# A change to a kernel

A Trainium2 kernel in raw Bass. Each change is traced through the code before it is run; then its result is given, and at the end why.

## The inputs

From the reference program:

~~~python
kernel_name = 'mk_seq_postln_d1_jaxref_r8_73ab13'
~~~

The reference program's inputs, by name, type and shape:

~~~text
L0_attn_x: float32 [2, 1024, 256]
L0_attn_qkv: float32 [256, 768]
L0_attn_o_proj: float32 [256, 256]
L0_attn_gamma: float32 [256]
L0_attn_beta: float32 [256]
L0_ffn_wq: float32 [256, 2048]
L0_ffn_bq: float32 [2048]
L0_ffn_wk: float32 [256, 2048]
L0_ffn_bk: float32 [2048]
L0_ffn_wv: float32 [256, 2048]
L0_ffn_bv: float32 [2048]
L0_ffn_wo: float32 [2048, 256]
L0_ffn_bo: float32 [256]
L0_ffn_ln1_w: float32 [256]
L0_ffn_ln1_b: float32 [256]
L0_ffn_ln2_w: float32 [256]
L0_ffn_ln2_b: float32 [256]
L0_ffn_w_gate: float32 [256, 4]
L0_ffn_we1: float32 [4, 256, 256]
L0_ffn_be1: float32 [4, 256]
L0_ffn_we2: float32 [4, 256, 256]
L0_ffn_be2: float32 [4, 256]
~~~

## The kernel

This version passes the check below. Parts that the changes do not touch are left out, as marked.

~~~python
from contextlib import ExitStack
import numpy as np
import concourse.bass as bass
from concourse import mybir
F32 = mybir.dt.float32
F32R = mybir.dt.float32r
BF16 = mybir.dt.bfloat16
ALU = mybir.AluOpType
ACT = mybir.ActivationFunctionType
AX = mybir.AxisListType
P = 128
BATCH, T, D = 2, 1024, 256
NT = T // P
KD = D // P
HEADS, HD = 16, 128
PAIRS = HEADS // 2
EXPERTS, INNER = 4, 256
EPS = 1e-5
CH = 512
NC = T // CH
TC = CH // P
# ... lines 22 to 27 left out
LAST = UNITS - 1
# ... lines 29 to 54 left out
    def __init__(self, sem, order, step=1):
        self.sem, self.step, self.signalled = sem, step, 0
        self.place = {key: n for n, key in enumerate(order)}
    def at(self, *key):
        return (self.place[key] + 1) * self.step
    def up(self, *key):
        assert self.place[key] == self.signalled, key
        self.signalled += 1
        return self.step
class Steps:
    def __init__(self, sem):
        self.sem, self.n = sem, 0
# ... lines 67 to 69 left out
def build(nc, A):
    with ExitStack() as ctx:
        def sb(name, shape, dt=F32):
            return ctx.enter_context(nc.sbuf_tensor(name, shape, dt))
        def sem(name):
            return ctx.enter_context(nc.semaphore(name))
        def event(name, order, step=1):
            return Event(sem(name), list(order), step)
# ... lines 78 to 81 left out
        ident = sb("ident", [P, P])
# ... lines 83 to 91 left out
        ln_b = vec[:, 6:12].rearrange("p (m k) -> p m k", k=KD)
# ... lines 93 to 98 stand in the diff
        bv_hi = sb("bv_hi", [P, D], F32R)
# ... lines 100 to 117 left out
        work = sb("work", [P, 7, CH])
        qb, qs, qc = work[:, 0:2, :], work[:, 2:4, :], work[:, 4:7, :]
# ... lines 120 to 125 stand in the diff
        wqk_hi = sb("wqk_hi", [P, 2, 2, KD, HD], F32R)
# ... lines 127 to 132 left out
        hf = sb("hf", [P, KD, CH])
# ... lines 134 to 142 left out
        logit = sb("logit", [P, NT, EXPERTS])
# ... lines 144 to 166 left out
        chunks = [(b, c) for b in range(BATCH) for c in range(NC)]
# ... lines 168 to 177 left out
        moe_ld = sem("moe_ld")
# ... lines 179 to 200 left out
        ln_f = event("ln_f", ln_tiles)
# ... lines 202 to 231 left out
        rope_done = event("rope_done", heads4)
# ... lines 233 to 246 left out
        o_lo = event("o_lo", outs2)
        rinv_done = event("rinv_done", [(u, c) for u in range(UNITS) for c in range(NC)])
        wo_mm = event("wo_mm", outs4)
        acc_done = event("acc_done", first4 + outs4)
# ... lines 251 to 256 stand in the diff
        gate_in = event("gate_in", [(b, n) for b in range(BATCH) for n in range(2)])
# ... lines 258 to 260 left out
        gelu_done = event("gelu_done", mids)
# ... lines 262 to 303 left out
        def tiles_of(c):
            return slice(TC * c, TC * (c + 1))
# ... lines 306 to 323 left out
        def m_bank(*use):
            return ps_m[:, shared[use] % 2, :]
# ... lines 326 to 331 left out
            return (2 + g // 4, g % 4) if g >= 0 else None
# ... lines 333 to 339 stand in the diff
                    kind, *key = list(shared)[n - 2]
# ... lines 341 to 370 left out
            def fold_product(m):
# ... lines 372 to 379 left out
            def half_transpose(g):
# ... lines 381 to 391 left out
            def ln_transpose(job, c):
# ... lines 393 to 402 left out
            def await_hT(job, c):
                ready = hT_event(job)
                pe.wait_ge(ready.sem, ready.at(job, c, KD - 1))
            def hT(b, k, cols):
                return hT_hi[:, b, k, cols], hT_lo[:, b, k, cols]
            def project_half(x, g):
# ... lines 409 to 420 left out
            def project_q(u, x):
# ... lines 422 to 443 left out
            def project_v(s, g):
# ... lines 445 to 498 left out
            def first_outputs(u, c, g):
# ... lines 500 to 525 left out
            def out_project(u, c, g):
                h = half_of(u)
                out = take_bank("wo", u, c, g)
                if g == 0:
                    pe.wait_ge(o_lo.sem, o_lo.at(u, c))
# ... lines 531 to 537 left out
            def bias_row():
                out = take_bank("bob")
# ... lines 540 to 554 stand in the diff
                if e == 0:
                    await_hT(4 + b, c)
# ... lines 557 to 565 left out
            def expert_out(b, u):
# ... lines 567 to 590 left out
                    last.then_inc(out_mm.sem, out_mm.up(b, n))
# ... lines 592 to 627 stand in the diff
                ln_transpose(1, 0)
                scores(0, 6)
                transposes(0, 5)
                ln_transpose(1, 1)
                scores(0, 7)
                project_q(1, 0)
# ... lines 634 to 652 stand in the diff
                transposes(1, 3)
# ... lines 654 to 661 stand in the diff
                scores(1, 7)
                project_q(2, 1)
                project_q(2, 2)
                transposes(1, 5)
                project_v(2, 0)
# ... lines 667 to 689 stand in the diff
                scores(2, 6)
# ... lines 691 to 696 left out
                project_v(3, 0)
                transposes(2, 6)
                scores(3, 0)
# ... lines 700 to 708 stand in the diff
                v_next = values_of(u) + 1
# ... lines 710 to 737 left out
            def ends():
# ... lines 739 to 786 left out
                ln_transpose(4, 0)
                transposes(LAST - 1, 7)
# ... lines 789 to 811 stand in the diff
                out_project(LAST, 0, 1)
# ... lines 813 to 821 left out
                expert_in(0, 2)
                expert_in(0, 3)
# ... lines 824 to 836 stand in the diff
                expert_out(0, 6)
                expert_in(1, 1)
# ... lines 839 to 858 left out
        def _(act):
            def load_weights():
                act.dma_start(vec[:, :], A["vectors"]).then_inc(vec_ld, 16)
            def double(b, c):
                act.wait_ge(rows_dve.sem, rows_dve.at(b, c, TC - 1))
                x = flat(acc[:, b, tiles_of(c), :])
                act.activation(x, x, ACT.Copy, scale=2.0).then_inc(doubled.sem, doubled.up(b, c))
# ... lines 866 to 871 stand in the diff
                               scale=S1_SCALE if m == 3 else 1.0).then_inc(fold_hi[m], 1)
            def half_affine(g):
# ... lines 874 to 876 left out
                for k in range(KD):
# ... lines 878 to 888 left out
                    else:
                        ins.then_inc(ln_f.sem, ln_f.up(0, 0, k))
            def ln_affine(job, c):
                m, b = LN_VECTORS[job], job % 2
                for k in range(KD):
                    act.wait_ge(ln_mm.sem, ln_mm.at(job, c, k))
                    n = ln_f.place[job, c, k] - KD
                    if n >= 0:
# ... lines 897 to 904 stand in the diff
                                       scale=ln_w[:, m, k:k + 1])
                    act.activation(hf[:, k, :], src, ACT.Identity, bias=ln_b[:, m, k:k + 1],
                                   scale=ln_w[:, m, k:k + 1]).then_inc(ln_f.sem, ln_f.up(job, c, k))
# ... lines 908 to 910 left out
            def ln_rows(job, c):
                b = job % 2
                before = (job, 0) if c else (job - 1, 1)
                act.wait_ge(ln_mm.sem, ln_mm.at(*before, KD - 1))
# ... lines 915 to 951 left out
            def high_first(u, x):
                j, c = QK_JC[x]
                act.wait_ge(qk_mm.sem, qk_mm.at(u, x))
                act.activation(qk_hi[:, u, j, c * CH:(c + 1) * CH], q_bank(u, x),
                               ACT.Copy).then_inc(first_hi.sem, first_hi.up(u, x))
            def add_bias(u, x):
# ... lines 958 to 962 left out
                before = q_before(u, x, 2)
# ... lines 964 to 967 left out
            def high_qk(u, x):
                j, c = QK_JC[x]
                act.wait_ge(rope_done.sem, rope_done.at(u, x))
                act.activation(qk_hi[:, u % 2, j, c * CH:(c + 1) * CH], qc[:, ring3(u, x), :],
                               ACT.Copy).then_inc(qk_hi_done.sem, qk_hi_done.up(u, x))
            def high_values(s, g):
                act.wait_ge(v_mm.sem, v_mm.at(s, g))
                act.activation(flat(v_hi[:, s % 2, 2 * g:2 * g + 2, :]), m_bank("v", s, g),
                               ACT.Copy).then_inc(v_hi_done.sem, v_hi_done.up(s, g))
            def high_qk_weights(p, h):
                act.wait_ge(wqk_ld.sem, wqk_ld.at(p, h))
                if p:
                    act.wait_ge(qk_mm.sem, qk_mm.at(unit_of(p - 1, 1, h), 3))
                act.activation(wqk_hi[:, h].rearrange("p j k n -> p (j k n)"), wst[:, 0, :], ACT.Copy,
                               scale=ROOT_SCALE).then_inc(wqk_hi_done.sem, wqk_hi_done.up(p, h))
# ... lines 983 to 987 left out
            def high_o_weights(p, h):
# ... lines 989 to 994 left out
            def exponent(u, i):
# ... lines 996 to 998 left out
                elif u:
                    before = (u - 1, i) if i < 4 else (u - 1, i + 2)
# ... lines 1001 to 1010 left out
            def high_o(u, c):
                act.wait_ge(pv_mm.sem, pv_mm.at(u, c))
                if (u < 4 or u >= LAST - 2) and (u, c) != (2, 0):
                    before = (u, 0) if c else (u - 1, 1)
                    act.wait_ge(wo_mm.sem, wo_mm.at(*before, 1))
                act.activation(oT_hi[:, :], m_bank("pv", u, c), ACT.Copy).then_inc(o_hi.sem, o_hi.up(u, c))
            def high_expert(m, e):
# ... lines 1018 to 1023 left out
                act.activation(we_dst(m, e, 0), wst[:, e % 2, :], ACT.Copy).then_inc(we_hi.sem, we_hi.up(m, e))
            def gelu_mid(b, n):
# ... lines 1026 to 1028 left out
                else:
                    act.wait_ge(rope_done.sem, rope_done.at(LAST, 3))
                act.activation(gelu[:, n % 2, :], m_bank("mid", b, n), ACT.Gelu,
                               bias=be1[:, n // 2 % EXPERTS, n % 2:n % 2 + 1]).then_inc(gelu_done.sem, gelu_done.up(b, n))
            def high_mid(b, n):
                u = n // 2
                act.wait_ge(gelu_done.sem, gelu_done.at(b, n))
# ... lines 1036 to 1041 left out
                act.activation(mid_part(0, u, n % 2), gelu[:, n % 2, :],
                               ACT.Copy).then_inc(mid_hi_done.sem, mid_hi_done.up(b, n))
            def gate_exps(b, n):
                act.wait_ge(gate_in.sem, gate_in.at(b, n))
                if n == 0:
                    act.activation(prob4[:, :, :], logit[:, :, :], ACT.Exp).then_inc(gate_exp.sem, gate_exp.up(b, 0))
                else:
                    act.activation(e21[:, :, :], g1[:, :, :], ACT.Exp).then_inc(gate_exp.sem, gate_exp.up(b, 1))
            def start():
# ... lines 1051 to 1055 left out
                high_first(0, 0)
                high_first(0, 1)
# ... lines 1058 to 1074 stand in the diff
                double(0, 1)
# ... lines 1076 to 1153 stand in the diff
                exponent(2, 7)
                add_bias(3, 3)
                high_values(3, 0)
# ... lines 1157 to 1171 stand in the diff
                v_next = values_of(u) + 1
# ... lines 1173 to 1210 left out
            def ends():
                exponent(LAST - 2, 4)
                add_bias(LAST - 1, 0)
                high_p(LAST - 2, 2)
# ... lines 1215 to 1220 stand in the diff
                high_qk(LAST - 1, 0)
                add_bias(LAST - 1, 2)
# ... lines 1223 to 1266 left out
                high_qk(LAST, 2)
# ... lines 1268 to 1279 stand in the diff
                high_o(LAST, 0)
# ... lines 1281 to 1289 stand in the diff
                gelu_mid(0, 1)
# ... lines 1291 to 1296 stand in the diff
                ln_rows(5, 0)
                high_o(LAST, 1)
# ... lines 1299 to 1309 left out
                gelu_mid(0, 9)
# ... lines 1311 to 1321 stand in the diff
# ... lines 1322 to 1371 left out
        def _(dve):
# ... lines 1373 to 1419 left out
            def scale_vectors():
                dve.wait_ge(vec_ld, 16)
                dve.tensor_scalar(flat(bqk[:, :, :]), vec[:, VEC_ROWS - 2 * HEADS:VEC_ROWS], ROOT_SCALE, None,
                                  ALU.mult).then_inc(bqk_done, 1)
            def ln_stats(job, c):
# ... lines 1425 to 1474 left out
            def ln_apply(job, c):
# ... lines 1476 to 1485 left out
                else:
                    if job or c:
                        before = (job, 0) if c else (job - 1, 1)
# ... lines 1489 to 1498 left out
            def low_first(u, x):
                j, c = QK_JC[x]
                cols = slice(c * CH, (c + 1) * CH)
                dve.wait_ge(first_hi.sem, first_hi.at(u, x))
                dve.tensor_tensor(qk_lo[:, u, j, cols], q_bank(u, x), qk_hi[:, u, j, cols].bitcast(F32),
                                  ALU.subtract).then_inc(first_lo.sem, first_lo.up(u, x))
            def rotate(u, x):
# ... lines 1506 to 1510 left out
                before = q_before(u, x, 3)
# ... lines 1512 to 1516 left out
            def low_values(s, g):
                dve.wait_ge(v_hi_done.sem, v_hi_done.at(s, g))
                part = (slice(None), s % 2, slice(2 * g, 2 * g + 2), slice(None))
                dve.tensor_tensor(flat(v_lo[part]), m_bank("v", s, g), flat(v_hi[part]).bitcast(F32),
                                  ALU.subtract).then_inc(v_lo_done.sem, v_lo_done.up(s, g))
            def low_qk_weights(p, h):
                dve.wait_ge(wqk_hi_done.sem, wqk_hi_done.at(p, h))
                whole = "p j k n -> p (j k n)"
                dve.scalar_tensor_tensor(wqk_lo[:, h].rearrange(whole), wst[:, 0, :], ROOT_SCALE,
                                         wqk_hi[:, h].rearrange(whole).bitcast(F32), ALU.mult,
                                         ALU.subtract).then_inc(wqk_lo_done.sem, wqk_lo_done.up(p, h))
            def add_value_bias(p, h):
# ... lines 1529 to 1542 left out
            def row_max(u, i):
                dve.wait_ge(s_mm.sem, s_mm.at(u, i))
                s = all_scores[:, score_range(i)]
                dve.tensor_tensor_reduce(s, s, causal[:, T - (i + 1) * P:T], -1.0, ABOVE_ALL, ALU.add, ALU.min,
                                         accum_out=nmax[:, u % 2, i:i + 1]).then_inc(max_done.sem, max_done.up(u, i))
            def low_p(u, i):
                for j, size in enumerate(TG[i]):
                    dve.wait_ge(t_hi.sem, t_hi.at(u, i, j))
                    slots, cols = transposed(i, j)
                    dve.tensor_tensor(pT_lo[:, slots, cols],
                                      t_bank(u, i, j)[:, 0:size * P].rearrange("p (j q) -> p j q", q=P),
                                      pT_hi[:, slots, cols].bitcast(F32), ALU.subtract).then_inc(t_lo.sem, t_lo.up(u, i, j))
            def low_o(u, c):
                dve.wait_ge(o_hi.sem, o_hi.at(u, c))
                dve.tensor_tensor(oT_lo[:, :], m_bank("pv", u, c), oT_hi[:, :].bitcast(F32),
                                  ALU.subtract).then_inc(o_lo.sem, o_lo.up(u, c))
            def invert(u, c):
                dve.wait_ge(exp_done.sem, exp_done.at(u, TC * c + TC - 1))
                dve.reciprocal(rinv[:, u % 2, tiles_of(c)], rsum[:, u % 2, tiles_of(c)]).then_inc(
                    rinv_done.sem, rinv_done.up(u, c))
            def accumulate(u, c, g):
# ... lines 1564 to 1570 left out
                else:
                    before = same_rows_before(u)
# ... lines 1573 to 1575 left out
                    else:
                        dve.wait_ge(acc_done.sem, acc_done.at(before, c, g))
                    dve.wait_ge(wo_mm.sem, wo_mm.at(u, c, g))
                    src = m_bank("wo", u, c, g)
                for t in range(2):
                    tile = TC * c + 2 * g + t
                    last = dve.scalar_tensor_tensor(acc[:, b, tile, :], src[:, t * D:(t + 1) * D],
                                                    rinv[:, u % 2, tile:tile + 1], acc[:, b, tile, :], ALU.mult, ALU.add)
# ... lines 1584 to 1591 stand in the diff
                link(dve.tensor_reduce(g1[:, :, :], logit[:, :, :], AX.X, ALU.max), gate_links)
                dve.tensor_tensor(logit[:, :, :], logit[:, :, :], g1[:, :, :].to_broadcast(wide),
                                  ALU.subtract).then_inc(gate_in.sem, gate_in.up(b, 0))
            def gating_2(b):
# ... lines 1596 to 1615 left out
                dve.tensor_tensor(g1[:, :, :], g4[:, :, :], g2[:, :, :], ALU.subtract).then_inc(
                    gate_in.sem, gate_in.up(b, 1))
            def gating_3(b):
# ... lines 1619 to 1625 left out
                dve.tensor_tensor(comb[:, b, :, :], is1[:, :, :], is2[:, :, :], ALU.add).then_inc(gated.sem, gated.up(b))
# ... lines 1627 to 1663 left out
            def start():
# ... lines 1665 to 1672 left out
                ln_stats(0, 1)
# ... lines 1674 to 1739 stand in the diff
# ... lines 1740 to 1744 left out
# ... lines 1745 to 1795 stand in the diff
# ... lines 1796 to 1834 left out
            def ends():
# ... lines 1836 to 1887 left out
                accumulate(LAST - 1, 0, 0)
# ... lines 1889 to 1919 stand in the diff
                ln_stats(5, 0)
# ... lines 1921 to 1984 left out
        def _(pool):
# ... lines 1986 to 2000 left out
            def ln_power(job, c):
# ... lines 2002 to 2027 left out
            def ln_low(job, c):
# ... lines 2029 to 2037 left out
            def low_o_weights(p, h):
                pool.wait_ge(wo_hi_done.sem, wo_hi_done.at(p, h))
                pool.tensor_tensor(wo_lo[:, h], wo_st[:, :], wo_hi[:, h].bitcast(F32),
                                   ALU.subtract).then_inc(wo_lo_done.sem, wo_lo_done.up(p, h))
# ... lines 2042 to 2052 left out
            def low_qk(u, x):
# ... lines 2054 to 2056 left out
                pool.tensor_tensor(qk_lo[:, u % 2, j, cols], qc[:, ring3(u, x), :], qk_hi[:, u % 2, j, cols].bitcast(F32),
                                   ALU.subtract).then_inc(qk_lo_done.sem, qk_lo_done.up(u, x))
            def low_expert(m, e):
                pool.wait_ge(we_hi.sem, we_hi.at(m, e))
                pool.tensor_tensor(we_dst(m, e, 1), wst[:, e % 2, :], we_dst(m, e, 0).bitcast(F32),
                                   ALU.subtract).then_inc(we_lo.sem, we_lo.up(m, e))
            def add_row(b, c):
                if b == 0 and c == 0:
                    pool.wait_ge(bob_done, 1)
                pool.wait_ge(acc_done.sem, acc_done.at(unit_of(PAIRS - 1, b, 1), c, 1))
                x = acc[:, b, tiles_of(c), :]
                pool.tensor_tensor(x, x, bob[:, :, :].to_broadcast([P, TC, D]),
                                   ALU.add).then_inc(bob_added.sem, bob_added.up(b, c))
            def add_x1(b, c):
# ... lines 2071 to 2076 left out
                pool.tensor_tensor(x, x, flat(x1_back[:, tiles_of(c), :]),
                                   ALU.add).then_inc(x1_added.sem, x1_added.up(b, c))
            def add_scaled(e):
# ... lines 2080 to 2086 left out
                pool.tensor_tensor(x, x, scaled, ALU.add).then_inc(bias_added.sem, bias_added.up(e))
            def low_mid(b, n):
                pool.wait_ge(mid_hi_done.sem, mid_hi_done.at(b, n))
                u = n // 2
                pool.tensor_tensor(mid_part(1, u, n % 2), gelu[:, n % 2, :], mid_part(0, u, n % 2).bitcast(F32),
                                   ALU.subtract).then_inc(mid_lo_done.sem, mid_lo_done.up(b, n))
            def low_last(g):
                b, u = LAST_EXPERT
                cols = slice(g * CH // 2, (g + 1) * CH // 2)
                for i in range(2):
                    pool.wait_ge(mid_hi_done.sem, mid_hi_done.at(b, 2 * u + i))
# ... lines 2098 to 2103 stand in the diff
            def start():
                half_power(0)
                half_power(1)
                ln_power(0, 1)
# ... lines 2108 to 2141 stand in the diff
                turn(n, 0)
# ... lines 2143 to 2153 left out
                if r == 3:
                    low_o_weights(p + 1, 1)
# ... lines 2156 to 2161 stand in the diff
                turn(LAST - 1, 2)
# ... lines 2163 to 2177 left out
                ln_low(4, 0)
                turn(LAST, 2)
# ... lines 2180 to 2190 stand in the diff
                low_mid(0, 1)
# ... lines 2192 to 2242 left out
        def _(sp):
# ... lines 2244 to 2257 left out
            def load_qk_weights(p, h):
                if (p, h) != (0, 0):
                    sp.wait_ge(wqk_lo_done.sem, wqk_lo_done.place[p, h])
                sp.dma_start(wst[:, 0, :], A["head_qk"][2 * p + h]).then_inc(wqk_ld.sem, wqk_ld.up(p, h))
# ... lines 2262 to 2271 left out
            def swap(u, x):
                sp.wait_ge(qb_done.sem, qb_done.at(u, x))
                before = q_before(u, x, 2)
# ... lines 2275 to 2282 left out
            def keep_x1(b, c):
                sp.wait_ge(ln_x1.sem, ln_x1.at(2 + b, c, TC - 1))
                sp.dma_start(spill[b, c], flat(acc[:, b, tiles_of(c), :])).then_inc(spilled[b, c], 16)
# ... lines 2286 to 2320 left out
            def load_vectors():
                sp.dma_start(bo[:, :], A["L0_ffn_bo"].partition_broadcast(P)).then_inc(bo_ld, 16)
                for k in range(KD):
                    sp.dma_start(w_gate[:, k, :], A["L0_ffn_w_gate"][k * P:(k + 1) * P, :]).then_inc(moe_ld, 16)
            def start():
# ... lines 2326 to 2332 left out
                load_x(1, 1)
# ... lines 2334 to 2356 stand in the diff
                if r == 0 and p + 1 < PAIRS:
                    load_qk_weights(p + 1, 0)
# ... lines 2359 to 2439 left out
~~~

## The check

Each version is built for the chip and then run in the instruction-level simulator with its race detector on. The run must end, and the outputs must be finite and agree with the reference within bounds. A version can fail by a data race, a semaphore race, a deadlock, NaN or inf, wrong values, a read of memory that it has not written, or a refusal by the build. The simulator fills memory that was never written with NaN and refuses most reads of bytes that still belong to an earlier tile.

## Change 1, to the kernel above

~~~diff
--- before.py
+++ after.py
@@ -93,6 +93,7 @@
         be1 = vec[:, 12:20].rearrange("p (e i) -> p e i", i=2)
         bv = vec[:, 20:36]
         w_gate = sb("w_gate", [P, KD, EXPERTS])
+        gate_w = sb("gate_w", [P, KD, 2 * EXPERTS], F32R)
         bqk = sb("bqk", [P, 2, HEADS])
         bo = sb("bo", [P, D])
         bv_sum = sb("bv_sum", [P, D])
@@ -120,6 +121,7 @@
         gelu = work[:, 0:2, :]
         be2 = work[:, 4:6, :].rearrange("p a (e n) -> p (a e) n", n=D)
         attn_st = work[:, 0:4, :]
+        gate_st = work[0:2 * EXPERTS, 2, :]
         wst = sb("wst", [P, 2, CH])
         wqk_st = wst[:, 0, :].rearrange("p (j k n) -> p j k n", j=2, k=KD)
         wo_st = sb("wo_st", [P, D])
@@ -251,6 +253,10 @@
         we_ld = [event(f"we_ld_{s}", [(m, e) for m, e in we_pieces if e % 2 == s], 16) for s in range(2)]
         we_hi = event("we_hi", we_pieces)
         we_lo = event("we_lo", we_pieces)
+        gate_w_hi = sem("gate_w_hi")
+        gate_w_lo = sem("gate_w_lo")
+        gate_sums = event("gate_sums", chunks)
+        gate_out = event("gate_out", chunks)
         gate_mm = event("gate_mm", chunks)
         gate_got = event("gate_got", chunks)
         gate_links = Steps(sem("gate_links"))
@@ -333,7 +339,7 @@
         block = ctx.enter_context(nc.Block())
         @block.tensor
         def _(pe):
-            freed = {"gate": gate_got, "pv": o_lo, "pvs": acc_done, "wo": acc_done, "mid": gelu_done}
+            freed = {"gate": gate_got, "sums": gate_out, "pv": o_lo, "pvs": acc_done, "wo": acc_done, "mid": gelu_done}
             def take_bank(*use):
                 n = len(shared)
                 if n >= 2:
@@ -540,15 +546,22 @@
                 pe.wait_ge(bv_lo_done, 1)
                 pe.matmul(out[:, 0:D], ones[:, :], bv_hi[:, :], start=True, stop=False)
                 pe.matmul(out[:, 0:D], ones[:, :], bv_lo[:, :], start=False, stop=True).then_inc(bob_mm, 1)
+            def gate_products(b, c):
+                out = take_bank("sums", b, c)
+                await_hT(4 + b, c)
+                if b == 0 and c == 0:
+                    pe.wait_ge(gate_w_lo, 1)
+                for k in range(KD):
+                    high, low = hT(b, k, slice(c * CH, (c + 1) * CH))
+                    pe.matmul(out[0:2 * EXPERTS, :], gate_w[:, k, :], high, start=(k == 0), stop=False)
+                    last = pe.matmul(out[0:2 * EXPERTS, :], gate_w[:, k, :], low, start=False, stop=(k == KD - 1))
+                last.then_inc(gate_sums.sem, gate_sums.up(b, c))
             def gate_logits(b, c):
                 out = take_bank("gate", b, c)
-                pe.wait_ge(ln_f.sem, ln_f.at(4 + b, c, KD - 1))
-                if b == 0 and c == 0:
-                    pe.wait_ge(moe_ld, 32)
+                pe.wait_ge(gate_out.sem, gate_out.at(b, c))
                 for t in range(TC):
-                    for k in range(KD):
-                        last = pe.matmul(out[:, t * EXPERTS:(t + 1) * EXPERTS], hf[:, k, t * P:(t + 1) * P],
-                                         w_gate[:, k, :], start=(k == 0), stop=(k == KD - 1))
+                    last = pe.transpose(out[:, 2 * t * EXPERTS:2 * (t + 1) * EXPERTS], gate_st[:, t * P:(t + 1) * P],
+                                        ident[0:2 * EXPERTS, 0:2 * EXPERTS])
                 last.then_inc(gate_mm.sem, gate_mm.up(b, c))
             def expert_in(b, u):
                 c, e = u // EXPERTS, u % EXPERTS
@@ -592,36 +605,36 @@
             def start():
                 first_warm()
                 warm(0)
+                fold_product(3)
                 warm(1)
                 warm(2)
-                fold_product(3)
                 warm(3)
+                half_transpose(0)
                 warm(4)
                 warm(5)
-                half_transpose(0)
                 half_transpose(1)
                 fold_product(4)
                 project_half(0, 0)
+                project_half(0, 1)
                 project_half(1, 0)
-                project_half(0, 1)
                 project_half(1, 1)
                 project_v(0, 0)
                 project_v(0, 1)
+                ln_transpose(0, 1)
                 scores(0, 0)
-                ln_transpose(0, 1)
                 scores(0, 1)
                 scores(0, 2)
+                scores(0, 3)
+                project_q(0, 2)
                 transposes(0, 0)
-                project_q(0, 2)
+                transposes(0, 1)
                 project_q(0, 3)
-                scores(0, 3)
-                transposes(0, 1)
                 project_v(0, 2)
+                transposes(0, 2)
                 scores(0, 4)
-                transposes(0, 2)
                 transposes(0, 3)
+                scores(0, 5)
                 first_outputs(0, 0, 0)
-                scores(0, 5)
                 project_v(0, 3)
                 first_outputs(0, 0, 1)
                 transposes(0, 4)
@@ -634,19 +647,19 @@
                 project_q(1, 1)
                 transposes(0, 6)
                 first_outputs(0, 1, 0)
+                project_v(1, 0)
                 project_q(1, 2)
                 scores(1, 0)
+                scores(1, 1)
+                scores(1, 2)
                 transposes(0, 7)
-                scores(1, 1)
-                project_v(1, 0)
                 project_q(1, 3)
-                scores(1, 2)
+                first_outputs(0, 1, 1)
                 transposes(1, 0)
-                first_outputs(0, 1, 1)
                 scores(1, 3)
+                transposes(1, 1)
                 project_v(1, 1)
                 project_v(1, 2)
-                transposes(1, 1)
                 scores(1, 4)
                 first_outputs(1, 0, 0)
                 transposes(1, 2)
@@ -654,8 +667,8 @@
                 ln_transpose(2, 0)
                 scores(1, 5)
                 first_outputs(1, 0, 1)
+                project_v(1, 3)
                 project_q(2, 0)
-                project_v(1, 3)
                 transposes(1, 4)
                 scores(1, 6)
                 ln_transpose(2, 1)
@@ -667,23 +680,23 @@
                 project_v(2, 1)
                 transposes(1, 6)
                 first_outputs(1, 1, 0)
+                scores(2, 0)
                 transposes(1, 7)
-                scores(2, 0)
                 scores(2, 1)
                 project_q(2, 3)
+                project_v(2, 2)
                 scores(2, 2)
+                transposes(2, 0)
                 scores(2, 3)
-                transposes(2, 0)
-                project_v(2, 2)
                 first_outputs(1, 1, 1)
                 project_q(3, 0)
+                transposes(2, 1)
+                transposes(2, 2)
                 scores(2, 4)
-                transposes(2, 1)
                 project_v(2, 3)
-                transposes(2, 2)
                 transposes(2, 3)
+                scores(2, 5)
                 project_q(3, 1)
-                scores(2, 5)
                 outputs(2, 0)
                 transposes(2, 4)
                 ln_transpose(3, 0)
@@ -700,9 +713,9 @@
                 ln_transpose(3, 1)
                 scores(3, 1)
                 scores(3, 2)
+                scores(3, 3)
                 transposes(2, 7)
                 project_v(3, 1)
-                scores(3, 3)
                 outputs(2, 1)
             def head(u):
                 n = u + 1
@@ -789,23 +802,25 @@
                 scores(LAST, 0)
                 scores(LAST, 1)
                 out_project(LAST - 1, 0, 1)
-                gate_logits(0, 0)
                 ln_transpose(4, 1)
                 scores(LAST, 2)
                 scores(LAST, 3)
+                gate_products(0, 0)
                 outputs(LAST - 1, 1)
                 transposes(LAST, 0)
                 transposes(LAST, 1)
-                gate_logits(0, 1)
+                gate_logits(0, 0)
                 transposes(LAST, 2)
                 transposes(LAST, 3)
                 scores(LAST, 4)
                 out_project(LAST - 1, 1, 0)
                 scores(LAST, 5)
                 outputs(LAST, 0)
+                gate_products(0, 1)
                 out_project(LAST - 1, 1, 1)
                 transposes(LAST, 4)
                 scores(LAST, 6)
+                gate_logits(0, 1)
                 out_project(LAST, 0, 0)
                 transposes(LAST, 5)
                 scores(LAST, 7)
@@ -824,13 +839,15 @@
                 out_project(LAST, 1, 1)
                 expert_out(0, 2)
                 expert_in(0, 4)
+                gate_products(1, 0)
+                expert_out(0, 3)
                 gate_logits(1, 0)
-                expert_out(0, 3)
                 ln_transpose(5, 1)
                 expert_out(0, 4)
                 expert_in(0, 5)
+                gate_products(1, 1)
+                expert_in(0, 6)
                 gate_logits(1, 1)
-                expert_in(0, 6)
                 expert_out(0, 5)
                 expert_in(0, 7)
                 expert_in(1, 0)
@@ -866,6 +883,17 @@
             def high_bias_row():
                 act.wait_ge(bv_added.sem, bv_added.at(PAIRS - 1, 1))
                 act.activation(bv_hi[:, :], bv_sum[:, :], ACT.Copy).then_inc(bv_hi_done, 1)
+            def high_gates():
+                act.wait_ge(moe_ld, 32)
+                act.activation(gate_w[:, :, 0:EXPERTS], w_gate[:, :, :], ACT.Copy).then_inc(gate_w_hi, 1)
+            def gate_rows(b, c):
+                act.wait_ge(gate_sums.sem, gate_sums.at(b, c))
+                if b or c:
+                    act.wait_ge(gate_mm.sem, gate_mm.at(b, 0) if c else gate_mm.at(b - 1, 1))
+                else:
+                    act.wait_ge(rope_done.sem, rope_done.at(LAST, 3))
+                act.activation(gate_st[:, :], m_bank("sums", b, c)[0:2 * EXPERTS, :],
+                               ACT.Copy).then_inc(gate_out.sem, gate_out.up(b, c))
             def high_fold(m):
                 act.wait_ge(fold_mm.sem, fold_mm.at(m))
                 act.activation(flat((wo_hi if m == 3 else wv_hi)[:, :, :]), m_bank("fold", m), ACT.Identity,
@@ -897,8 +925,6 @@
                         before = ln_tiles[n]
                         ready = hT_event(before[0])
                         act.wait_ge(ready.sem, ready.at(*before))
-                        if before[0] >= 4:
-                            act.wait_ge(gate_mm.sem, gate_mm.at(before[0] - 4, before[1]))
                     src = m_bank("ln", job, c, k) if job else ps_s[:, KD * c + k, :]
                     if not job:
                         act.activation(hT_hi[:, b, k, c * CH:(c + 1) * CH], src, ACT.Identity, bias=ln_b[:, m, k:k + 1],
@@ -1058,17 +1084,18 @@
                 high_values(0, 0)
                 high_values(0, 1)
                 ln_affine(0, 1)
+                double(0, 0)
                 exponent(0, 0)
+                exponent(0, 1)
+                high_first(0, 2)
+                exponent(0, 2)
                 high_p(0, 0)
-                high_first(0, 2)
-                double(0, 0)
-                exponent(0, 1)
+                high_p(0, 1)
                 high_first(0, 3)
-                high_p(0, 1)
-                exponent(0, 2)
-                high_values(0, 2)
                 exponent(0, 3)
                 high_p(0, 2)
+                high_qk_weights(0, 0)
+                high_values(0, 2)
                 high_p(0, 3)
                 high_values(0, 3)
                 exponent(0, 4)
@@ -1076,78 +1103,76 @@
                 exponent(0, 5)
                 high_p(0, 4)
                 ln_affine(1, 0)
+                double(1, 0)
+                ln_affine(1, 1)
                 high_p(0, 5)
-                ln_affine(1, 1)
                 exponent(0, 6)
                 high_first(1, 0)
                 high_p(0, 6)
                 exponent(0, 7)
                 high_first(1, 1)
                 high_first(1, 2)
+                high_values(1, 0)
+                exponent(1, 0)
                 high_p(0, 7)
-                exponent(1, 0)
-                high_values(1, 0)
-                double(1, 0)
-                high_qk_weights(0, 0)
-                double(1, 1)
                 high_first(1, 3)
-                high_p(1, 0)
+                ln_rows(2, 0)
                 exponent(1, 1)
                 exponent(1, 2)
-                ln_rows(2, 0)
+                high_p(1, 0)
+                high_p(1, 1)
                 high_values(1, 1)
+                exponent(1, 3)
                 high_values(1, 2)
-                high_p(1, 1)
-                exponent(1, 3)
                 exponent(1, 4)
                 high_p(1, 2)
                 high_p(1, 3)
                 ln_affine(2, 0)
                 ln_rows(2, 1)
-                add_bias(2, 0)
                 high_o_weights(0, 0)
                 exponent(1, 5)
                 high_values(1, 3)
+                add_bias(2, 0)
                 high_v_weights(0)
                 high_p(1, 4)
                 ln_affine(2, 1)
-                exponent(1, 6)
                 add_bias(2, 1)
                 add_bias(2, 2)
+                exponent(1, 6)
                 high_p(1, 5)
-                high_qk_weights(0, 1)
+                high_values(2, 0)
                 high_qk(2, 0)
-                high_values(2, 0)
+                high_qk(2, 1)
                 high_values(2, 1)
-                high_qk(2, 1)
                 high_p(1, 6)
                 exponent(1, 7)
+                high_qk_weights(0, 1)
+                double(1, 1)
+                high_p(1, 7)
                 exponent(2, 0)
-                high_p(1, 7)
                 add_bias(2, 3)
+                high_p(2, 0)
+                high_qk(2, 2)
                 ln_rows(3, 0)
-                high_p(2, 0)
-                exponent(2, 1)
-                high_qk(2, 2)
                 high_values(2, 2)
                 high_qk(2, 3)
+                exponent(2, 1)
                 exponent(2, 2)
                 add_bias(3, 0)
+                exponent(2, 3)
                 high_p(2, 1)
-                exponent(2, 3)
+                high_p(2, 2)
                 high_values(2, 3)
-                high_p(2, 2)
                 high_p(2, 3)
+                exponent(2, 4)
                 add_bias(3, 1)
-                exponent(2, 4)
                 high_qk(3, 0)
                 exponent(2, 5)
                 high_o(2, 0)
                 high_p(2, 4)
                 ln_affine(3, 0)
+                ln_rows(3, 1)
                 high_qk(3, 1)
-                high_o_weights(0, 1)
-                ln_rows(3, 1)
                 exponent(2, 6)
                 add_bias(3, 2)
                 high_p(2, 5)
@@ -1157,15 +1182,16 @@
                 high_p(2, 6)
                 ln_affine(3, 1)
                 high_p(2, 7)
-                high_values(3, 1)
                 exponent(3, 0)
+                exponent(3, 1)
                 high_qk(3, 2)
                 high_qk(3, 3)
-                exponent(3, 1)
+                high_o_weights(0, 1)
                 exponent(3, 2)
+                high_values(3, 1)
                 exponent(3, 3)
+                high_o(2, 1)
                 high_p(3, 0)
-                high_o(2, 1)
                 high_p(3, 1)
             def head(u):
                 n = u + 1
@@ -1215,6 +1241,7 @@
                 high_p(LAST - 2, 3)
                 add_bias(LAST - 1, 1)
                 high_bias_row()
+                high_gates()
                 exponent(LAST - 2, 5)
                 high_o(LAST - 2, 0)
                 high_p(LAST - 2, 4)
@@ -1268,12 +1295,12 @@
                 exponent(LAST, 3)
                 high_expert(1, 0)
                 high_qk(LAST, 3)
+                gate_rows(0, 0)
                 high_p(LAST, 0)
                 high_o(LAST - 1, 1)
                 high_p(LAST, 1)
                 high_p(LAST, 2)
                 high_p(LAST, 3)
-                gate_exps(0, 0)
                 high_expert(1, 1)
                 high_expert(1, 2)
                 exponent(LAST, 4)
@@ -1281,9 +1308,10 @@
                 high_p(LAST, 4)
                 exponent(LAST, 5)
                 high_p(LAST, 5)
+                gate_rows(0, 1)
                 exponent(LAST, 6)
-                gate_exps(0, 1)
                 high_p(LAST, 6)
+                gate_exps(0, 0)
                 exponent(LAST, 7)
                 gelu_mid(0, 0)
                 high_mid(0, 0)
@@ -1291,6 +1319,7 @@
                 high_p(LAST, 7)
                 gelu_mid(0, 2)
                 high_mid(0, 1)
+                gate_exps(0, 1)
                 high_mid(0, 2)
                 high_expert(1, 3)
                 gelu_mid(0, 3)
@@ -1311,11 +1340,13 @@
                 high_mid(0, 8)
                 ln_rows(5, 1)
                 high_mid(0, 9)
+                gate_rows(1, 0)
                 ln_affine(5, 1)
                 gelu_mid(0, 10)
                 high_mid(0, 10)
                 gelu_mid(0, 11)
                 high_mid(0, 11)
+                gate_rows(1, 1)
                 gelu_mid(0, 12)
                 high_mid(0, 12)
                 gate_exps(1, 0)
@@ -1584,8 +1615,9 @@
                 last.then_inc(acc_done.sem, acc_done.up(u, c, g))
             def gate_copy(b, c):
                 dve.wait_ge(gate_mm.sem, gate_mm.at(b, c))
-                dve.tensor_copy(logit[:, tiles_of(c), :], m_bank("gate", b, c)[:, 0:TC * EXPERTS].rearrange(
-                    "p (t e) -> p t e", e=EXPERTS)).then_inc(gate_got.sem, gate_got.up(b, c))
+                both = m_bank("gate", b, c)[:, 0:2 * TC * EXPERTS]
+                dve.tensor_reduce(logit[:, tiles_of(c), :], both.rearrange("p (t h e) -> p t e h", h=2, e=EXPERTS), AX.X,
+                                  ALU.add).then_inc(gate_got.sem, gate_got.up(b, c))
             def gating_1(b):
                 wide = [P, NT, EXPERTS]
                 dve.wait_ge(gate_got.sem, gate_got.at(b, 1))
@@ -1674,66 +1706,66 @@
                 low_first(0, 0)
                 low_first(0, 1)
                 ln_apply(0, 1)
+                ln_stats(1, 0)
+                row_max(0, 0)
+                add_value_bias(0, 0)
                 low_values(0, 0)
-                row_max(0, 0)
+                row_max(0, 1)
                 low_values(0, 1)
                 split_first(1)
+                row_max(0, 2)
+                low_first(0, 2)
                 low_p(0, 0)
-                scale_vectors()
-                row_max(0, 1)
-                ln_stats(1, 0)
-                low_first(0, 2)
-                low_first(0, 3)
-                row_max(0, 2)
                 row_max(0, 3)
                 low_p(0, 1)
+                low_first(0, 3)
+                ln_stats(1, 1)
+                low_p(0, 2)
                 low_values(0, 2)
+                row_max(0, 4)
+                low_p(0, 3)
                 ln_apply(1, 0)
                 invert(0, 0)
-                ln_stats(1, 1)
-                add_value_bias(0, 0)
                 accumulate(0, 0, 0)
-                low_p(0, 2)
-                low_p(0, 3)
-                row_max(0, 4)
+                row_max(0, 5)
                 low_values(0, 3)
-                row_max(0, 5)
                 accumulate(0, 0, 1)
+                low_p(0, 4)
                 ln_apply(1, 1)
-                low_p(0, 4)
+                ln_stats(2, 0)
                 row_max(0, 6)
+                scale_vectors()
                 low_p(0, 5)
-                ln_stats(2, 0)
+                row_max(0, 7)
                 low_first(1, 0)
-                row_max(0, 7)
                 low_first(1, 1)
-                low_p(0, 6)
+                low_qk_weights(0, 0)
                 invert(0, 1)
                 accumulate(0, 1, 0)
+                ln_apply(2, 0)
                 row_max(1, 0)
+                low_p(0, 6)
+                low_values(1, 0)
+                row_max(1, 1)
                 low_first(1, 2)
                 low_p(0, 7)
-                row_max(1, 1)
-                low_values(1, 0)
+                row_max(1, 2)
                 low_first(1, 3)
-                low_p(1, 0)
-                low_qk_weights(0, 0)
-                ln_apply(2, 0)
-                row_max(1, 2)
                 accumulate(0, 1, 1)
                 ln_stats(2, 1)
+                low_p(1, 0)
                 row_max(1, 3)
                 low_values(1, 1)
+                low_p(1, 1)
                 low_values(1, 2)
-                low_p(1, 1)
                 invert(1, 0)
                 row_max(1, 4)
                 accumulate(1, 0, 0)
                 low_p(1, 2)
                 low_p(1, 3)
                 ln_apply(2, 1)
+                row_max(1, 5)
                 accumulate(1, 0, 1)
-                row_max(1, 5)
                 ln_stats(3, 0)
                 rotate(2, 0)
                 low_values(1, 3)
@@ -1745,51 +1777,51 @@
                 low_values(2, 0)
                 row_max(1, 7)
                 low_p(1, 6)
+                low_values(2, 1)
+                row_max(2, 0)
                 invert(1, 1)
-                low_qk_weights(0, 1)
-                low_values(2, 1)
                 accumulate(1, 1, 0)
-                row_max(2, 0)
                 low_p(1, 7)
-                row_max(2, 1)
                 rotate(2, 3)
                 ln_apply(3, 0)
+                row_max(2, 1)
+                add_value_bias(0, 1)
                 row_max(2, 2)
-                low_values(2, 2)
+                low_qk_weights(0, 1)
                 row_max(2, 3)
                 low_p(2, 0)
+                low_values(2, 2)
                 accumulate(1, 1, 1)
                 ln_stats(3, 1)
                 low_p(2, 1)
+                row_max(2, 4)
                 rotate(3, 0)
-                row_max(2, 4)
-                invert(2, 0)
+                low_p(2, 2)
                 low_values(2, 3)
-                low_p(2, 2)
                 low_p(2, 3)
                 row_max(2, 5)
                 rotate(3, 1)
                 low_o(2, 0)
+                ln_apply(3, 1)
+                row_max(2, 6)
+                invert(2, 0)
+                accumulate(2, 0, 0)
                 low_p(2, 4)
-                ln_apply(3, 1)
-                accumulate(2, 0, 0)
-                row_max(2, 6)
                 accumulate(2, 0, 1)
                 row_max(2, 7)
                 rotate(3, 2)
                 low_p(2, 5)
                 rotate(3, 3)
                 low_values(3, 0)
+                low_p(2, 6)
                 row_max(3, 0)
-                add_value_bias(0, 1)
-                low_p(2, 6)
                 row_max(3, 1)
                 low_p(2, 7)
                 row_max(3, 2)
                 low_values(3, 1)
                 row_max(3, 3)
+                low_o(2, 1)
                 invert(2, 1)
-                low_o(2, 1)
             def head(u):
                 n = u + 1
                 v_next = values_of(u) + 1
@@ -1889,31 +1921,31 @@
                 low_p(LAST - 1, 6)
                 ln_apply(4, 1)
                 accumulate(LAST - 1, 0, 1)
-                gate_copy(0, 0)
                 row_max(LAST, 0)
                 low_p(LAST - 1, 7)
                 row_max(LAST, 1)
                 row_max(LAST, 2)
+                gate_copy(0, 0)
                 row_max(LAST, 3)
                 low_o(LAST - 1, 1)
                 low_p(LAST, 0)
                 low_p(LAST, 1)
-                gate_copy(0, 1)
-                gating_1(0)
                 invert(LAST - 1, 1)
                 invert(LAST, 0)
                 low_p(LAST, 2)
                 low_p(LAST, 3)
                 row_max(LAST, 4)
                 accumulate(LAST - 1, 1, 0)
-                gating_2(0)
                 row_max(LAST, 5)
                 low_o(LAST, 0)
                 low_p(LAST, 4)
                 row_max(LAST, 6)
+                gate_copy(0, 1)
+                gating_1(0)
                 accumulate(LAST - 1, 1, 1)
                 low_p(LAST, 5)
                 accumulate(LAST, 0, 0)
+                gating_2(0)
                 row_max(LAST, 7)
                 accumulate(LAST, 0, 1)
                 low_p(LAST, 6)
@@ -2098,6 +2130,10 @@
                     ins = pool.tensor_tensor(mid_part(1, u, i)[:, cols], gelu[:, i, cols],
                                              mid_part(0, u, i)[:, cols].bitcast(F32), ALU.subtract)
                 ins.then_inc(last_lo[g], 1)
+            def low_gates():
+                pool.wait_ge(gate_w_hi, 1)
+                pool.tensor_tensor(gate_w[:, :, EXPERTS:2 * EXPERTS], w_gate[:, :, :],
+                                   gate_w[:, :, 0:EXPERTS].bitcast(F32), ALU.subtract).then_inc(gate_w_lo, 1)
             def low_bias_row():
                 pool.wait_ge(bv_hi_done, 1)
                 pool.tensor_tensor(bv_lo[:, :], bv_sum[:, :], bv_hi[:, :].bitcast(F32), ALU.subtract).then_inc(bv_lo_done, 1)
@@ -2108,34 +2144,34 @@
                 ln_power(1, 0)
                 ln_power(1, 1)
                 ln_low(1, 0)
+                ln_power(2, 0)
                 ln_low(1, 1)
-                ln_power(2, 0)
                 ln_power(2, 1)
                 ln_low(2, 0)
+                low_o_weights(0, 0)
                 low_v_weights(0)
+                ln_power(3, 0)
                 ln_low(2, 1)
                 turn(2, 0)
-                low_o_weights(0, 0)
                 turn(2, 1)
                 low_qk(2, 0)
                 low_qk(2, 1)
-                ln_power(3, 0)
                 turn(2, 2)
+                low_qk(2, 2)
                 turn(2, 3)
-                low_qk(2, 2)
                 low_qk(2, 3)
                 turn(3, 0)
                 ln_power(3, 1)
+                low_qk(3, 0)
                 turn(3, 1)
-                low_o_weights(0, 1)
                 ln_low(3, 0)
-                low_qk(3, 0)
                 low_qk(3, 1)
                 turn(3, 2)
                 turn(3, 3)
                 low_qk(3, 2)
                 low_qk(3, 3)
                 ln_low(3, 1)
+                low_o_weights(0, 1)
             def head(u):
                 n = u + 1
                 p, r = pair_of(u), (u - 2) % 4
@@ -2156,6 +2192,7 @@
             def ends():
                 turn(LAST - 1, 0)
                 low_bias_row()
+                low_gates()
                 turn(LAST - 1, 1)
                 low_qk(LAST - 1, 0)
                 low_qk(LAST - 1, 1)
@@ -2180,11 +2217,11 @@
                 turn(LAST, 3)
                 low_qk(LAST, 2)
                 low_qk(LAST, 3)
+                ln_low(4, 1)
                 low_expert(1, 0)
                 low_expert(1, 1)
                 add_x1(0, 0)
                 add_x1(0, 1)
-                ln_low(4, 1)
                 add_row(1, 0)
                 low_mid(0, 0)
                 ln_power(5, 0)
@@ -2334,23 +2371,23 @@
                 load_o_weights(0, 0)
                 load_v_weights(0)
                 load_rope()
+                swap(2, 0)
                 load_v_weights(1)
-                swap(2, 0)
                 load_qk_weights(0, 1)
                 swap(2, 1)
                 load_o_weights(0, 1)
                 swap(2, 2)
                 swap(2, 3)
+                swap(3, 0)
                 keep_x1(0, 0)
-                swap(3, 0)
                 keep_x1(1, 0)
+                load_qk_weights(1, 0)
+                load_vectors()
+                keep_x1(0, 1)
                 swap(3, 1)
                 swap(3, 2)
                 keep_x1(1, 1)
                 swap(3, 3)
-                load_qk_weights(1, 0)
-                load_vectors()
-                keep_x1(0, 1)
             def head(u):
                 n, p, r = u + 1, pair_of(u), (u - 2) % 4
                 swap(n, 0)
~~~

### Trace

1. Hunks in order.
- Allocations: new `gate_w` [128, 2, 8] F32R, and `gate_st = work[0:8, 2, :]`, a view inside `qs`.
- Semaphores: `gate_w_hi`, `gate_w_lo`, and events `gate_sums` and `gate_out` over `chunks`.
- PE: `freed` gains `"sums"`; `gate_products` is new; `gate_logits` becomes four transposes of `gate_st`. The `start()` list is reordered. In `ends()`, the gate calls move.
- ACT: `high_gates` and `gate_rows` are new; `ln_affine` loses its wait on `gate_mm`; the lists are reordered.
- DVE: `gate_copy` becomes a `tensor_reduce`. The lists are reordered, with `gate_copy(0, 0)` moved among the `row_max(LAST, ...)` calls.
- Pool: `low_gates` is new; `ln_low(4, 1)` moves up; other reorders.
- SP: swaps, `keep_x1`, `load_qk_weights(1, 0)` and `load_vectors` are reordered.

2. Who writes `gate_w` before PE reads it? ACT writes columns 0:4 after `act.wait_ge(moe_ld, 32)`, two DMAs of 16 each. Pool writes columns 4:8 after `pool.wait_ge(gate_w_hi, 1)`. PE waits `pe.wait_ge(gate_w_lo, 1)` at (0, 0) before its first matmul. Pool's increment follows ACT's, so one wait covers both halves. The chain closes. Growth is 2·8·4 = 64 bytes per partition, which is small.

3. Shapes of the product. The stationary `gate_w[:, k, :]` is 128×8, the moving operand 128×512, and the output `out[0:8, :]` is 512 fp32, one 2 KiB bank as the Trainium skill's PSUM page allows. Flags: k=0 high starts, k=0 low and k=1 high accumulate, k=1 low stops. That is one group over one region, with a single start.

4. Shapes of the transposes. `gate_st[:, t*128:(t+1)*128]` is [8, 128], the identity is 8×8, and the output is [128, 8] at columns 8t. For t=3 the columns are 24:32. `gate_copy` reads `[:, 0:32]` as (t h e) with h=2, e=4, permuted to p t e h, and adds over h. For t=0, e=1 it adds columns 1 and 5, the high and low weight sums. The result [128, 4, 4] matches `logit[:, tiles_of(c), :]`. Values agree.

5. Does the removed `gate_mm` wait in `ln_affine` leave `hf` unprotected? The old `gate_logits` read `hf`; the new one reads `gate_st`, and `gate_products` reads `hT_hi`/`hT_lo` after `await_hT(4 + b, c)`. The remaining wait on `ready` still covers the low-part reader of `hf`. The removed wait lost its reader, so nothing is exposed.

6. Does `gate_st` collide with `qs`? `gate_rows(0, 0)` waits `rope_done.at(LAST, 3)`, the last entry of that event. Later writes wait `gate_mm` for the previous chunk: (0,1) waits (0,0), (1,0) waits (0,1), (1,1) waits (1,0). The printed lines order reuse against PE's reads. Other uses of `work[:, 2]` in `ends()` lie in omitted lines.

7. Event order of the new counters. PE issues `gate_products` as (0,0), (0,1), (1,0), (1,1), and `gate_logits` in the same sequence, as ACT does `gate_rows`. Each `up` assertion holds, values 1 to 4.

8. Now the queue order around chunk (0, 0), since a new ACT stage sits between two PE stages. PE: `scores(LAST, 3)`, `gate_products(0, 0)`, `outputs(LAST - 1, 1)`, `transposes(LAST, 0)`, `transposes(LAST, 1)`, `gate_logits(0, 0)`. The last begins with `pe.wait_ge(gate_out.sem, gate_out.at(b, c))`, a wait for value 1.

`gate_out` is raised only in `gate_rows`. On ACT the printed order is `exponent(LAST, 3)`, `high_expert(1, 0)`, `high_qk(LAST, 3)`, `gate_rows(0, 0)`, `high_p(LAST, 0)`. So `gate_out` = 1 requires ACT to have passed `exponent(LAST, 3)`.

9. What does `exponent(LAST, 3)` need? Its first lines are omitted, but it follows `row_max(LAST, 3)`: that call rewrites the scores in place with the causal mask and writes `nmax[:, u % 2, i:i + 1]`, and signals `max_done.up(u, i)`. The exponential depends on those results, so ACT must wait for `max_done` at (LAST, 3).

10. Where is `row_max(LAST, 3)` on DVE? After the change: `row_max(LAST, 0)`, `low_p(LAST - 1, 7)`, `row_max(LAST, 1)`, `row_max(LAST, 2)`, `gate_copy(0, 0)`, `row_max(LAST, 3)`. `gate_copy(0, 0)` starts with `dve.wait_ge(gate_mm.sem, gate_mm.at(b, c))`, value 1. `gate_mm` reaches 1 only when PE's `gate_logits(0, 0)` finishes.

11. Does the ring close?
- DVE `gate_copy(0, 0)` waits for PE `gate_logits(0, 0)`.
- PE `gate_logits(0, 0)` waits for ACT `gate_rows(0, 0)`.
- ACT `gate_rows(0, 0)` stands behind `exponent(LAST, 3)` on its own queue.
- `exponent(LAST, 3)` waits for DVE `row_max(LAST, 3)`, which stands behind `gate_copy(0, 0)`.

The Trainium skill's PSUM page states that the ScalarE and VectorE queues are strict FIFO, so neither can step around its blocked entry. Before the change, `gate_logits(0, 0)` waited on `ln_f` and the weight load, with no ACT stage behind `exponent(LAST, 3)`, so the ring did not exist.

12. Is the second chunk similar? DVE's `gate_copy(0, 1)` comes after `row_max(LAST, 6)`, and ACT's `gate_rows(0, 1)` comes after `exponent(LAST, 5)` and before `exponent(LAST, 6)`. That one has no ring: row maximum 5 already precedes the copy.

13. Weighing. Data flow, shapes, weights and the reuse of `gate_st` hold on the printed lines. The four-edge ring at chunk (0, 0) is met on every schedule, with `gate_mm` and `gate_out` both stuck at 0. Only the `max_done` wait inside `exponent` is unseen, and the in-place mask and `nmax` require it. The forecast is that the run stops, with DVE, PE and ACT each waiting on another.

Verdict before the run: it deadlocks (chance of passing: 3 in 100).

### Result

The version deadlocked.

~~~text
DeadlockException: Deadlock detected!
simulate(): machine quiescent with 22 timeline(s) still parked — deadlock:
  core 0 I-11838: parked on SemWait { wait: SyncWait { sync_type: semaphore, id: 192, ant_name: Some("max_done"), wait_mode: sem_ge_imm, wait_value: Some(268), wait_reg: None }, receive_overhead_ns: 4 }
  core 0 I-15213: parked on SemWait { wait: SyncWait { sync_type: semaphore, id: 212, ant_name: Some("gate_mm"), wait_mode: sem_ge_imm, wait_value: Some(1), wait_reg: None }, receive_overhead_ns: 7 }
  core 0 I-16718: parked on SemWait { wait: SyncWait { sync_type: semaphore, id: 186, ant_name: Some("qk_hi_done"), wait_mode: sem_ge_imm, wait_value: Some(128), wait_reg: None }, receive_overhead_ns: 35 }
[cut]
~~~

## Trying a fix

Step 11's ring: `max_done` 268 is (33, 3) in `exponent(LAST, 3)`; `gate_mm` 1 is `gate_copy(0, 0)`. Step 12 misses another: `gate_rows(0, 1)` follows `high_p(LAST, 5)`, whose `transposes(LAST, 5)` follows `gate_logits(0, 1)`. Both must open; the message is cut.

~~~diff
--- before.py
+++ after.py
@@ -1308,9 +1308,9 @@
                 high_p(LAST, 4)
                 exponent(LAST, 5)
+                gate_rows(0, 1)
                 high_p(LAST, 5)
-                gate_rows(0, 1)
                 exponent(LAST, 6)
+                gate_exps(0, 0)
                 high_p(LAST, 6)
-                gate_exps(0, 0)
                 exponent(LAST, 7)
                 gelu_mid(0, 0)
@@ -1926,9 +1926,9 @@
                 row_max(LAST, 1)
                 row_max(LAST, 2)
-                gate_copy(0, 0)
                 row_max(LAST, 3)
                 low_o(LAST - 1, 1)
                 low_p(LAST, 0)
                 low_p(LAST, 1)
+                gate_copy(0, 0)
                 invert(LAST - 1, 1)
                 invert(LAST, 0)
~~~

`row_max(LAST, 3)` now precedes the copy, and `gate_rows(0, 1)` needs only products that PE issues before `gate_logits(0, 1)`. `gate_exps(0, 0)` moves ahead of `high_p(LAST, 6)`, so that `gating_2(0)`, and the bank that `accumulate(LAST, 0, 1)` frees, cannot depend on a later transpose. The left-out places of `gating_3`, `ln_low(5, 1)` and other uses of `work[:, 2]` could still hide a ring or a race, but a pass is more likely. Chance of passing: 77 in 100.

The patched version deadlocked.

~~~text
DeadlockException: Deadlock detected!
simulate(): machine quiescent with 29 timeline(s) still parked — deadlock:
  core 0 I-11868: parked on SemWait { wait: SyncWait { sync_type: semaphore, id: 202, ant_name: Some("wo_mm"), wait_mode: sem_ge_imm, wait_value: Some(124), wait_reg: None }, receive_overhead_ns: 8 }
  core 0 I-11870: parked on DeviceAcquire { device: Engine { engine: Activation, component: WAIT_STAGE }, role: OTHER, parts: DeviceParts { mask: 65535, mode: 0 } }
  core 0 I-11872: parked on DeviceAcquire { device: Engine { engine: Activation, component: WAIT_STAGE }, role: OTHER, parts: DeviceParts { mask: 65535, mode: 0 } }
  core 0 I-11874: parked on DeviceAcquire { device: Engine { engine: Activation, component: WAIT_STAGE }, role: OTHER, parts: DeviceParts { mask: 65535, mode: 0 } }
[cut]
~~~

### A second try, on top of the first

The first try opened both rings it named; another, hidden one now shows. `wo_mm` 124 is (32, 1, 1), four outputs for each unit from 2. `high_o(LAST, 0)` waits for it on ACT; the other printed entries queue there and the rest is cut. On PE, change 1 put `gate_products(0, 1)` between `outputs(LAST, 0)` and `out_project(LAST - 1, 1, 1)`. `take_bank` waits for the use two back, so that projection waits for `o_lo` of (LAST, 0), which `low_o(LAST, 0)` raises only after `high_o(LAST, 0)`. The product must follow the projection. Then `gate_logits(0, 1)` takes the projection's bank and waits for `accumulate(LAST - 1, 1, 1)`, so `gate_copy(0, 1)` and `gating_1(0)` must follow that on DVE.

~~~diff
--- before.py
+++ after.py
@@ -817,6 +817,6 @@
                 scores(LAST, 5)
                 outputs(LAST, 0)
+                out_project(LAST - 1, 1, 1)
                 gate_products(0, 1)
-                out_project(LAST - 1, 1, 1)
                 transposes(LAST, 4)
                 scores(LAST, 6)
@@ -1941,7 +1941,7 @@
                 low_p(LAST, 4)
                 row_max(LAST, 6)
+                accumulate(LAST - 1, 1, 1)
                 gate_copy(0, 1)
                 gating_1(0)
-                accumulate(LAST - 1, 1, 1)
                 low_p(LAST, 5)
                 accumulate(LAST, 0, 0)
~~~

The projection's bank now waits for `accumulate(LAST - 1, 1, 0)`, the product's for `low_o(LAST, 0)`, and the logits' for `accumulate(LAST - 1, 1, 1)`; each stands ahead of anything that needs its waiter. The bank sequence from `out_project(LAST, 0, 0)` on keeps its order. The second batch's gate calls, whose DVE places are left out, and other uses of `work[:, 2]` remain the chief risks. Chance of passing: 73 in 100.

The patched version passed the check.

The run confirms that the version ends and agrees with the reference in the simulator; the patched version was not run on a chip. The patch cures the rings and keeps the change.

- "opened both rings": the second run shows only the first open; it stopped before `gate_rows(0, 1)`.
- "needs only products": it also waits for `gate_mm`.
- "must follow": only with ACT's order kept.

Moving `gate_exps(0, 0)` guards a guess at left-out lines and is unproven.

## Why change 1 failed

The rule comes from the code and a skill page: each engine's entries run in printed order, and the Trainium skill's PSUM page calls the ScalarE and VectorE queues strict FIFO. A wait may therefore not need anything that stands behind it. Before the change `gate_logits` waited for no new ACT copy, so neither `gate_copy(0, 0)` nor the gate calls of chunk (0, 1) could depend on a later entry.

The second run showed a further fault, in the bank order. `take_bank` makes each use wait until the use two places back is freed, so a new use changes the waits of the two uses after it. Before the change, the use two back from `out_project(LAST - 1, 1, 1)` was `out_project(LAST - 1, 1, 0)`, freed by an accumulate that needs nothing later.

A chip would hang too: the in-order queues wait on semaphores that nothing can raise. The failing version was not run on a chip.

The trace in hindsight. The forecast was right, and by the right cause: steps 8 to 11 hold. One detail of step 8 is off: `gate_logits` begins with `take_bank`, and the quoted wait line comes after it; the ring is the same.

Step 12 is false: "That one has no ring". It compared `gate_rows(0, 1)` only with the exponents and skipped `high_p(LAST, 5)`. No step counted the uses in `take_bank` either, so the bank ring around `gate_products(0, 1)` was missed. The failing version therefore holds three rings; the patched version removes them.

Step 9 rested on the left-out first lines of `exponent`; the first message's wait on `max_done` supports it, though the message does not name the engine. The `high_p` wait behind the second ring is in left-out lines too, though `low_p` shows that it reads the bank that the transposes fill. No printed message shows that ring; it is read from the printed order and that wait. Step 6 left other users of `work[:, 2]` open; the passing run supports that in the simulator only.

To carry over. When a direct PE computation gains an ACT stage between two PE calls, check each engine's list for every entry ahead of the new call, the `high_p` calls as well as the exponents, and ask whether any of them needs work queued behind the waiting PE or DVE call. Where the new call also takes a bank in turn, recount, for it and for the uses after it, which earlier use must be freed first.
